# A change to a kernel

A Trainium2 kernel in raw Bass. Each change is traced through the code before it is run; then its result is given, and at the end why.

## The inputs

From the reference program:

~~~python
kernel_name = 'mk_conv_attn_hybrid_d2_conv_nchw128_r2_aab419'
~~~

The reference program's inputs, by name, type and shape:

~~~text
x: float32 [4, 64, 32, 32]
L0_conv_W_in_f: float32 [64, 256]
L0_conv_conv_w_f: float32 [128, 2]
L0_conv_conv_b_f: float32 [128]
L0_conv_W_x_f: float32 [128, 40]
L0_conv_W_dt_f: float32 [8, 128]
L0_conv_b_dt_f: float32 [128]
L0_conv_A_log_f: float32 [128, 16]
L0_conv_D_f: float32 [128]
L0_conv_W_out_f: float32 [128, 64]
L0_conv_W_in_b: float32 [64, 256]
L0_conv_conv_w_b: float32 [128, 2]
L0_conv_conv_b_b: float32 [128]
L0_conv_W_x_b: float32 [128, 40]
L0_conv_W_dt_b: float32 [8, 128]
L0_conv_b_dt_b: float32 [128]
L0_conv_A_log_b: float32 [128, 16]
L0_conv_D_b: float32 [128]
L0_conv_W_out_b: float32 [128, 64]
L0_conv_gn_gamma: float32 [64]
L0_conv_gn_beta: float32 [64]
L1_attn_Wq: float32 [64, 64]
L1_attn_Wk: float32 [64, 64]
L1_attn_Wv: float32 [64, 64]
L1_ffn_sigma: float32 [16]
L1_ffn_phi: float32 [2048, 16]
L1_ffn_M_u: float32 [4, 3, 64, 64]
L1_ffn_M_phi_plus: float32 [4, 16, 64, 64]
L1_ffn_M_phi_minus: float32 [4, 16, 64, 64]
L1_ffn_log_weights: float32 [4]
L1_ffn_gumbel: float32 [4]
~~~

## The kernel

This version passes the check below. Parts that the changes do not touch are left out, as marked.

~~~python
from contextlib import ExitStack
import concourse.bass as bass
from concourse import mybir
F32 = mybir.dt.float32
BF16 = mybir.dt.bfloat16
F32R = mybir.dt.float32r
ALU = mybir.AluOpType
ACT = mybir.ActivationFunctionType
AX = mybir.AxisListType
B = 4
C = 64
L = 1024
H = 512
D = 128
N = 16
R = 8
# ... lines 17 to 19 left out
DIRS = "fb"
DEEP = 4
PAIR = 4
DECAYS = 3
Y_LAG = 3
TILES = L // 128
SPANS = TILES // 2
SPAN = 2 * 128
EXPERTS = 4
# ... lines 29 to 36 left out
PARTS = 3
BC = 2 * N
DT_ROW = PARTS * BC
# ... lines 40 to 48 stand in the diff
        return
    engine.wait_ge(semaphore, count)
class Shared:
    pass
def attention_tensors(nc, ctx):
    def sb(name, shape, dt=F32):
        return ctx.enter_context(nc.sbuf_tensor(name, shape, dt))
    a = Shared()
    a.ident = sb("ident", [128, 128])
# ... lines 58 to 74 left out
def norm_tensors(nc, ctx):
    def sb(name, shape, dt=F32):
        return ctx.enter_context(nc.sbuf_tensor(name, shape, dt))
    g = Shared()
    g.cols = sb("gn_cols", [C, 2])
    g.both = sb("mixed_and_low", [128, L])
    g.mixed = g.both[0:C, :]
# ... lines 82 to 91 left out
def norm_squares(nc, act, g, b, junk, data):
    act.wait_ge(g.mixed_ready, b + 1)
    nc.scalar.activation(junk, data, ACT.Square, scale=GN_COUNT ** -0.5,
                         accum_out=g.sums[:, 1:2]).then_inc(g.squared_ready, 1)
# ... lines 96 to 115 left out
def norm_scale(nc, dve, g, b):
# ... lines 117 to 123 left out
    nc.vector.tensor_scalar(gn[:, 5:6], gn[:, 6:7], g.cols[:, 1:2], None, ALU.add).then_inc(g.ready, 1)
def norm_silu(nc, act, g, b):
    act.wait_ge(g.ready, b + 1)
    nc.scalar.activation(g.mixed[:, :], g.mixed[:, :], ACT.Silu, scale=g.gn[:, 4:5],
                         bias=g.gn[:, 5:6]).then_inc(g.act_ready, 1)
TOKEN_NORM = 5
def center_tokens(nc, dve, semaphore, count, v, cen, sq, small, lo=0, hi=TILES):
    v, cen, sq, small = v[:, lo:hi, :], cen[:, lo:hi, :], sq[:, lo:hi, :], small[:, :, lo:hi]
    def chain(step, instruction):
        instruction.then_inc(semaphore, 1)
        dve.wait_ge(semaphore, count + step)
# ... lines 135 to 139 left out
    nc.vector.tensor_scalar(small[:, 1, :], small[:, 1, :], 1.0 / C, LN_EPS, ALU.mult, ALU.add).then_inc(semaphore, 1)
def mamba_stage(nc, ins, a, g, e, x1):
    with ExitStack() as ctx:
        def sb(name, shape, dt=F32):
            return ctx.enter_context(nc.sbuf_tensor(name, shape, dt))
        def sem(name):
            return ctx.enter_context(nc.semaphore(name))
        x_pair = sb("x_pair", [2 * C, B, L + 1])
        x_flat = x_pair.rearrange("c b t -> c (b t)")
        packed_in = [sb(f"packed_in_{d}", [2 * C, 3, D]) for d in DIRS]
        w_in, taps, w_gate = ([p[:, j, :] for p in packed_in] for j in range(3))
        w_conv = [sb(f"w_conv_{d}", [2 * C, D]) for d in DIRS]
        packed_inner = [sb(f"packed_inner_{d}", [D, DT_ROW + R + C + N + 2]) for d in DIRS]
        w_x = [p[:, 0:DT_ROW + R] for p in packed_inner]
        w_out = [p[:, DT_ROW + R:DT_ROW + R + C] for p in packed_inner]
        a_log = [p[:, DT_ROW + R + C:DT_ROW + R + C + N] for p in packed_inner]
        cols = [p[:, DT_ROW + R + C + N:] for p in packed_inner]
# ... lines 157 to 163 stand in the diff
        bc_rows = nc.dram_tensor("bc_rows", (2, 2 * N, L), F32, kind="Internal").ap()
# ... lines 165 to 173 stand in the diff
        hidden = [sb(f"hidden_{i}", [D, L]) for i in range(DEEP)]
        b_wide = [sb(f"b_wide_{i}", [D, L]) for i in range(BC_DEEP)]
        c_wide = [sb(f"c_wide_{i}", [D, L]) for i in range(BC_DEEP)]
        drive = [sb(f"drive_{i}", [D, L]) for i in range(2)]
        prod = [sb(f"prod_{i}", [D, L]) for i in range(PAIR)]
        mixed = g.mixed
        xn_t = z_raw[0:C, :]
        cen, sq = (soft[:, j * H:(j + 1) * H].rearrange("p (i c) -> p i c", c=C) for j in range(2))
        xn = a.late[:, H:2 * H].rearrange("p (i c) -> p i c", c=C)
        ps_x = ctx.enter_context(nc.psum_tensor("ps_x", [128, L], F32))
        ps_d = ctx.enter_context(nc.psum_tensor("ps_d", [128, L], F32))
        ps_y = ctx.enter_context(nc.psum_tensor("ps_y", [128, L], F32))
        ps_w = ctx.enter_context(nc.psum_tensor("ps_w", [128, L], F32))
        names = """weights_in x_in z_taken consts w_conv_ready a_ready bc_out
# ... lines 188 to 200 stand in the diff
         ) = [sem(name) for name in names.split()]
        first_in = [sem(f"first_in_{d}") for d in DIRS]
        b_in = [sem(f"b_in_{i}") for i in range(BC_DEEP)]
        c_in = [sem(f"c_in_{i}") for i in range(BC_DEEP)]
        FIRST = 16 * 3, 16
        WEIGHTS = 16 * (2 * 3 + 1)
# ... lines 207 to 219 stand in the diff
            return own_states(last).index(s) % DECAYS
        def decay_freed(u, s, last=False):
            at = own_states(last).index(s) - DECAYS
            if at >= 0:
                return N * u + own_states(last)[at] + 1
            return N * (u - 1) + [p for p in own_states(False) if decay_slot(p) == at + DECAYS][-1] + 1
        def halves(t):
            return [t[:, h * H:(h + 1) * H] for h in range(L // H)]
        with nc.Block() as block:
            @block.sync
            def _(sp):
# ... lines 231 to 236 left out
                for i, d in enumerate(DIRS):
# ... lines 238 to 240 left out
                    sp.dma_start(w_dt[i][DT_ROW:DT_ROW + R, :], ins[f"W_dt_{d}"]).then_inc(weights_in, 16)
                    sp.dma_start(w_dt[i][DT_ROW + R:DT_ROW + R + 1, :], ins[f"b_dt_{d}"]).then_inc(weights_in, 16)
                sp.dma_start(g.cols[:, :], ins["gn_cols"]).then_inc(weights_in, 16)
# ... lines 244 to 254 left out
                def store_rows(u, i):
                    sp.wait_ge(dt_low_ready, u + 1)
                    at_least(sp, prod_ready, N * (u - 1))
                    sp.dma_start(bc_rows[i], dt_low[BC_ROW:BC_ROW + 2 * N, :]).then_inc(bc_out, 16)
                def drive_done(u, s):
                    if s in shared(u == 2 * B - 1):
# ... lines 261 to 279 stand in the diff
                        if s == 12 and u < 2 * B - 1:
                            store_rows(u + 1, 1 - i)
# ... lines 282 to 291 left out
            def _(pool):
                zeros = [x_pair[C:, :, 0:1], x_pair[0:C, :, L:], ident[:, :]]
                for i, part in enumerate(zeros):
                    nc.gpsimd.memset(part, 0.0).then_inc(consts, 1)
                    pool.wait_ge(consts, i + 1)
                nc.gpsimd.memset(dt_low[DT_ROW:, :], 1.0).then_inc(consts, 1)
# ... lines 298 to 303 left out
                for i, (part, value) in enumerate(((a.mask[:, :, :, :], 0.0), (a.mask_t[:, :, :, :], 0.0),
                                                   (e.quarter[:, :], 0.25))):
                    nc.gpsimd.memset(part, value).then_inc(a.zeros, 1)
# ... lines 307 to 320 left out
                nc.gpsimd.tensor_tensor(e.sigma4[:, :], e.sigma[:, :], e.quarter[:, :], ALU.pow).then_inc(e.softmax_ready, 1)
                def residual(b):
# ... lines 323 to 332 stand in the diff
                        for s in range(N):
                            n, k = u * N + s, i * N + s
                            pool.wait_ge(hidden_ready, n + 1)
                            pool.wait_ge(c_in[s % BC_DEEP], 16 * (u * (N // BC_DEEP) + s // BC_DEEP + 1))
                            at_least(pool, prod_summed, n - PAIR + 1)
# ... lines 338 to 346 stand in the diff
                                if i == 1 and s == 8:
                                    residual(b - 1)
# ... lines 349 to 351 left out
                            if i == 1 and last and s == 5:
                                pool.wait_ge(ln_step, TOKEN_NORM)
                                nc.gpsimd.tensor_tensor(a.small[:, 2, :], a.small[:, 1, :], a.minus_half[:, :],
# ... lines 355 to 361 stand in the diff
                batch(B - 1, last=True)
            @block.tensor
            def _(pe):
                def project(i, b, w, done, ps=ps_w):
                    for h, out in enumerate(halves(ps)):
                        mm = nc.tensor.matmul(out, w, x_flat[:, bass.ds(b * (L + 1) + i + h * H, H)], start=True, stop=True)
                    mm.then_inc(done, 1)
# ... lines 369 to 375 stand in the diff
                    scanned(u - 1, WIDE_SHARED[0])
                    project(i, b, w_conv[i][:, :], xp_ready)
# ... lines 378 to 384 stand in the diff
                    for h, out in enumerate(halves(ps_w)):
# ... lines 386 to 416 stand in the diff
                    for h, out in enumerate(halves(ps_y)):
                        for i in range(2):
                            mm = nc.tensor.matmul(out[0:C, :], w_out[i], halves(gated[i])[h],
                                                  start=(i == 0), stop=(i == 1))
                    mm.then_inc(out_ready, 1)
                def batch(b, first=False, last=False):
                    for i in range(2):
                        u = 2 * b + i
                        for s in range(N):
                            n, k = u * N + s, i * N + s
                            v, j, bv = u + 1, 1 - i, (b if i == 0 else b + 1)
                            ahead = not (last and i == 1)
# ... lines 429 to 441 stand in the diff
                                        pe.wait_ge(first_in[1], FIRST[1])
                                        pe.wait_ge(w_conv_ready, 2)
                                    if first and i == 1:
                                        pe.wait_ge(x_in, X_LOADS)
# ... lines 446 to 466 stand in the diff
                                                 x1[:, SPAN * delta + parity:SPAN * (delta + 1):2], ident[0:C, 0:C])
                    mm.then_inc(tok_psum, 1)
                def normed():
                    pe.wait_ge(xn_ready, 1)
                    pe.wait_ge(tok_ready, 1)
                    scanned(2 * B - 1, LAST_SHARE[-1])
                    for t in range(TILES):
                        mm = nc.tensor.transpose(ps_w[0:C, t * 128:(t + 1) * 128], xn[:, t, :], ident[:, :])
# ... lines 475 to 487 left out
                def values():
                    pe.wait_ge(k_ready, 1)
                    for t in range(TILES):
                        mm = nc.tensor.matmul(ps_w[:, t * C:(t + 1) * C], xn_t[:, t * 128:(t + 1) * 128], a.wv[:, :],
# ... lines 492 to 497 left out
                project(0, 0, w_conv[0][:, :], xp_ready)
                pe.wait_ge(weights_in, WEIGHTS)
# ... lines 500 to 508 stand in the diff
                batch(B - 1, last=True)
                for k in range(2 * N - Y_LAG, 2 * N):
                    sum_states(2 * N * (B - 1) + k, k)
# ... lines 512 to 514 left out
            def _(act):
                def take_z(u, i, first=False):
                    act.wait_ge(z_ready, u + 1)
                    if not first:
                        at_least(act, gate_ready, u)
# ... lines 520 to 528 stand in the diff
                    nc.scalar.activation(gate[i][:, :], z_raw[:, :], ACT.Silu).then_inc(gate_ready, 1)
                def norm_take(b):
                    act.wait_ge(out_ready, b + 1)
                    at_least(act, g.x1_ready, b)
                    at_least(act, g.rows_out, 16 * b)
                    nc.scalar.activation(mixed[:, :], ps_y[0:C, :], ACT.Copy, accum_out=g.sums[:, 0:1]).then_inc(g.mixed_ready, 1)
                def take_low(u, i):
# ... lines 536 to 538 left out
                    nc.scalar.activation(dt_low[BC_ROW:DT_ROW + R, :], ps_w[BC_ROW:DT_ROW + R, :],
                                         ACT.Copy).then_inc(dt_low_ready, 1)
                def softplus_exp(u, i, first=False, squared=0):
                    act.wait_ge(dt_psum_ready, u + 1)
                    at_least(act, g.squared_ready, squared)
# ... lines 544 to 550 stand in the diff
                    act.wait_ge(exp_ready, u + 2)
                    at_least(act, minus_one_ready, u - 1)
                    nc.scalar.activation(one_plus[:, :], soft[:, :], ACT.Identity, bias=1.0).then_inc(one_plus_ready, 1)
                    act.wait_ge(one_plus_ready, u + 1)
                    if not first:
                        act.wait_ge(gate_ready, u + 1)
                        nc.scalar.activation(z_raw[:, :], one_plus[:, :], ACT.Copy, bias=-1.0).then_inc(minus_one_ready, 1)
                    at_least(act, hidden_ready, N * (u - 1))
                    at_least(act, dtx_ready, u - 1)
                    nc.scalar.activation(dt[i][:, :], one_plus[:, :], ACT.Ln).then_inc(ln_ready, 1)
                def take_dt(u, i):
                    act.wait_ge(dt_summed, u)
                    nc.scalar.activation(dt[i][:, :], ps_w[:, :], ACT.Copy).then_inc(dt_ready, 1)
                def keep_dtx(u):
# ... lines 565 to 570 stand in the diff
                    nc.scalar.activation(decay[decay_slot(s, last)][:, :], dt[i][:, :], ACT.Exp,
                                         scale=a_neg[i][:, s:s + 1]).then_inc(decay_ready, 1)
                def shared_decay_of(u, i, s, taken, count):
                    act.wait_ge(taken, count)
                    nc.scalar.activation((ps_w if s in WIDE_SHARED else ps_d)[:, :], dt[i][:, :], ACT.Exp,
                                         scale=a_neg[i][:, s:s + 1]).then_inc(share_decay, 1)
                def batch(b, first=False, last=False):
                    for i in range(2):
                        u = 2 * b + i
                        v, j = u + 1, 1 - i
                        final = last and i == 1
                        for s in range(N):
# ... lines 583 to 596 stand in the diff
                                if s == 9:
                                    act.wait_ge(xnt_psum, 1)
                                    nc.scalar.activation(xn_t, ps_w[0:C, :], ACT.Copy).then_inc(xnt_ready, 1)
                                if s == 12:
                                    act.wait_ge(q_psum, 1)
                                    nc.scalar.activation(a.q_parts[:, :], ps_w[:, :], ACT.Copy,
                                                         scale=float(C) ** -0.5).then_inc(q_high_ready, 1)
                                if s == 15:
                                    act.wait_ge(k_psum, 1)
                                    nc.scalar.activation(a.k_high[:, :], ps_w[:, :], ACT.Copy).then_inc(k_high_ready, 1)
                                continue
                            if first and i == 0 and s == 1:
                                act.wait_ge(e.w_step, 2)
                                nc.scalar.activation(e.w[:, 2, :], e.w[:, 0, :], ACT.Exp,
                                                     bias=e.w[:, 1, 0:1]).then_inc(e.softmax_ready, 1)
                            if s == 2:
                                take_z(v, j, first=first and i == 0)
                                shared_decay_of(u, i, POOL_STATES[0], hidden_ready, u * N + POOL_STATES[0])
                                shared_decay_of(u, i, WIDE_SHARED[0], z_taken, v)
                            if s == 3:
                                if first and i == 0:
                                    act.wait_ge(z_kept, 1)
                                    nc.scalar.activation(gate[0][:, :], gate[0][:, :], ACT.Silu).then_inc(gate_ready, 1)
                                silu_gate(v, j)
                                if not first:
                                    if i == 0:
# ... lines 623 to 634 stand in the diff
                            if s == 10:
# ... lines 636 to 639 left out
                            if s == N - 1:
# ... lines 641 to 646 stand in the diff
                nc.scalar.preload_act_table_set("natural_log_exp_and_others")
                take_low(0, 0)
                act.wait_ge(a_log_ready, 2)
# ... lines 650 to 655 left out
                nc.scalar.activation(gate[0][:, :], ps_y[:, :], ACT.Copy).then_inc(z_kept, 1)
# ... lines 657 to 659 left out
                act.wait_ge(drive_ready, 1)
                keep_dtx(0)
# ... lines 662 to 667 stand in the diff
                batch(B - 1, last=True)
                norm_take(B - 1)
            @block.vector
            def _(dve):
                def first_dt():
                    dve.wait_ge(exp_ready, 2)
                    nc.vector.scalar_tensor_tensor(out=z_raw[:, :], in0=ps_w[:, :], scalar=0.0, in1=soft[:, :],
                                                   op0=ALU.max, op1=ALU.add).then_inc(sum_step, 1)
                    dve.wait_ge(one_plus_ready, 1)
                    dve.wait_ge(sum_step, 1)
                    nc.vector.scalar_tensor_tensor(out=z_raw[:, :], in0=one_plus[:, :], scalar=-1.0, in1=z_raw[:, :],
                                                   op0=ALU.add, op1=ALU.subtract).then_inc(sum_step, 1)
                    dve.wait_ge(ln_ready, 1)
# ... lines 681 to 702 stand in the diff
                    order = slice(None) if i == 0 else slice(None, None, -1)
                    if s in shared(final):
                        dve.wait_ge(share_decay, shared_before(u, s, final) + 1)
# ... lines 706 to 713 stand in the diff
                def center_x():
                    dve.wait_ge(tok_ready, 1)
                    center_tokens(nc, dve, ln_step, 0, a.tok, cen, sq, a.small)
                def norm_x():
                    dve.wait_ge(ln_rstd, 1)
                    nc.vector.tensor_tensor(xn, cen, a.small[:, 2, :].unsqueeze(2).to_broadcast([128, TILES, C]),
                                            ALU.mult).then_inc(xn_ready, 1)
                def split_q():
                    dve.wait_ge(q_high_ready, 1)
                    nc.vector.scalar_tensor_tensor(out=a.q_parts[C:, :], in0=ps_w[C:, :], scalar=float(C) ** -0.5,
# ... lines 724 to 732 left out
                def take_values():
                    dve.wait_ge(v_psum, 1)
                    nc.vector.tensor_copy(a.v_one[:, :, 0:C], ps_w[:, 0:H].rearrange("p (i c) -> p i c", i=TILES)
                                          ).then_inc(v_ready, 1)
                first_attention = {4: center_x, 6: norm_x, 13: split_q}
                def batch(b, first=False, last=False):
                    for i in range(2):
                        u = 2 * b + i
                        final = last and i == 1
                        if not (first and i == 0):
                            dve.wait_ge(dtx_kept, u + 1)
# ... lines 744 to 753 stand in the diff
                            if s == N - 2 and not final:
# ... lines 755 to 765 left out
                nc.vector.tensor_tensor(w_conv[0][:, :], w_in[0], taps[0], ALU.mult).then_inc(w_conv_ready, 1)
                dve.wait_ge(consts, CONSTS)
                dve.wait_ge(weights_in, WEIGHTS)
                for i in range(2):
                    nc.vector.tensor_scalar(a_log[i], a_log[i], A_LOG_MAX, None, ALU.min).then_inc(a_log_ready, 1)
                dve.wait_ge(first_in[1], FIRST[1])
                nc.vector.tensor_tensor(w_conv[1][:, :], w_in[1], taps[1], ALU.mult).then_inc(w_conv_ready, 1)
                dve.wait_ge(exp_ready, 1)
# ... lines 774 to 781 stand in the diff
                    batch(b)
# ... lines 783 to 787 left out
def attention_stage(nc, ins, a, g, e, x1, x2, u_all, u_high, u_low):
    with ExitStack() as ctx:
        def sb(name, shape, dt=F32):
            return ctx.enter_context(nc.sbuf_tensor(name, shape, dt))
        def sem(name):
            return ctx.enter_context(nc.semaphore(name))
        ident, small = a.ident, a.small
# ... lines 795 to 840 left out
        def halves(t):
            return [t[:, h * H:(h + 1) * H] for h in range(L // H)]
        with nc.Block() as block:
# ... lines 844 to 884 left out
            def _(pe):
# ... lines 886 to 894 left out
                def normed(b):
                    pe.wait_ge(xn_ready, b)
                    at_least(pe, k_ready, b - 1)
                    for i in range(TILES):
                        h, at = divmod(i * 128, H)
# ... lines 900 to 919 left out
                def scores(b, lo, hi):
# ... lines 921 to 923 left out
                    for c in range(lo, hi):
                        i, at, n = pieces[c]
# ... lines 926 to 972 left out
                def turn_back(b, d, rows, back):
                    half, at = divmod(SPAN * d, H)
# ... lines 975 to 981 left out
                def slot(b):
                    ahead, after = b + 1 < B, b + 2 < B
# ... lines 984 to 1049 left out
            def _(act):
# ... lines 1051 to 1105 left out
                def slot(b):
                    ahead, after = b + 1 < B, b + 2 < B
# ... lines 1108 to 1158 left out
            def _(dve):
# ... lines 1160 to 1210 left out
                def reduce(b, lo, hi):
                    for c in range(lo, hi):
                        i, at, n = pieces[c]
# ... lines 1214 to 1234 left out
                def output(b, d):
# ... lines 1236 to 1239 left out
                    for j in range(2):
                        last = nc.vector.scalar_tensor_tensor(out=x2[:, 2 * d + j, b, :], in0=got[:, j, 0:C],
# ... lines 1242 to 1244 left out
                def slot(b):
                    ahead, after = b + 1 < B, b + 2 < B
# ... lines 1247 to 1308 left out
def weight_tensors(nc, ctx):
    def sb(name, shape, dt=F32):
        return ctx.enter_context(nc.sbuf_tensor(name, shape, dt))
# ... lines 1312 to 1326 left out
def expert_tensors(nc, ctx, e):
    def sb(name, shape, dt=F32):
        return ctx.enter_context(nc.sbuf_tensor(name, shape, dt))
# ... lines 1330 to 1352 left out
        for half in (0, C):
# ... lines 1354 to 1358 left out
    for slot in range(2):
# ... lines 1360 to 1375 left out
def expert_weights(nc, dve, e):
# ... lines 1377 to 1388 left out
    at = 8 + EXPERTS - 1
# ... lines 1390 to 1398 left out
        which, i = divmod(j, EXPERTS)
# ... lines 1400 to 1445 left out
HEAD = 128
# ... lines 1447 to 1451 left out
def turn_tokens(nc, att, u_all, q, banks):
    for i in range(TILES):
        bank, at = divmod(128 * (i // 2), 2 * HEAD)
        mm = nc.tensor.transpose(banks[bank].rearrange("p (a i) -> p a i", a=2)[:, i % 2, at:at + 128],
                                 u_all[:, i, 2 * q:2 * q + 2, :].rearrange("p b c -> p (b c)"), att.ident[:, :])
# ... lines 1457 to 1464 left out
def add_out(nc, dst, w_block, data, first=False):
    return nc.tensor.matmul(dst, w_block, data, start=first, stop=True, skip_group_check=True)
def taps_and_residual(nc, att, e, x2, u_t, q):
# ... lines 1468 to 1470 left out
        add_out(nc, dst, w_block, data, first=bank not in cleared)
        cleared.add(bank)
    for a in range(2):
        for tap in range(AR_TAPS):
            parity = (a + tap) % 2
            back = (tap + parity - a) // 2
            def held(lo, hi):
# ... lines 1478 to 1490 left out
def expert_stage(nc, ins, att, e, x2, u_all, u_high, u_low, out):
# ... lines 1492 to 1497 left out
    with ExitStack() as ctx:
        def sb(name, shape, dt=F32):
            return ctx.enter_context(nc.sbuf_tensor(name, shape, dt))
        def sem(name):
            return ctx.enter_context(nc.semaphore(name))
# ... lines 1503 to 1687 left out
def kernel(**inputs):
# ... lines 1689 to 1695 left out
    for d in DIRS:
        w_in, conv_w, w_x = given[f"W_in_{d}"], given[f"conv_w_{d}"], given[f"W_x_{d}"]
# ... lines 1698 to 1721 left out
~~~

## The check

Each version is built for the chip and then run in the instruction-level simulator with its race detector on. The run must end, and the outputs must be finite and agree with the reference within bounds. A version can fail by a data race, a semaphore race, a deadlock, NaN or inf, wrong values, a read of memory that it has not written, or a refusal by the build. The simulator fills memory that was never written with NaN and refuses most reads of bytes that still belong to an earlier tile.

## Change 1, to the kernel above

~~~diff
--- before.py
+++ after.py
@@ -40,9 +40,11 @@
 BC_ROW = DT_ROW - BC
 BC_DEEP = 4
 POOL_STATES = (2, 3, 6, 9, 15)
+TURNED_STATES = (4, 7, 10)
 WIDE_SHARED = POOL_STATES[1:4]
 DRIVE_OF = {2: 0, 3: 1, 6: 0, 9: 1, 15: 0}
 SHARE = len(POOL_STATES)
+TURNED = len(TURNED_STATES)
 SHARE_AHEAD = 3
 def at_least(engine, semaphore, count):
     if isinstance(count, int) and count <= 0:
@@ -157,7 +159,7 @@
         w_dt = [sb(f"w_dt_{d}", [128, D]) for d in DIRS]
         a_neg = [sb(f"a_neg_{d}", [D, N]) for d in DIRS]
         ident = a.ident
-        xc = [sb(f"xc_{d}", [D, L]) for d in DIRS]
+        xc = sb("xc", [D, L])
         gate = [sb(f"gate_{d}", [D, L]) for d in DIRS]
         dt = [sb(f"dt_{d}", [D, L]) for d in DIRS]
         dtx = sb("dtx", [D, L])
@@ -165,9 +167,10 @@
         gated = [sb(f"gated_{d}", [D, L]) for d in DIRS]
         z_raw = sb("z_raw", [D, L])
         soft = sb("soft", [D, L])
-        rectified = sb("rectified", [D, L])
+        dtx_t = sb("dtx_t", [128, TILES, D])
+        drive_t = sb("drive_t", [128, TILES, D])
+        b_t = sb("b_t", [128, TILES, N])
         minus_ident = sb("minus_ident", [128, 128])
-        skip = [sb(f"skip_{d}", [D, D]) for d in DIRS]
         one_plus = a.late[:, 0:L]
         dt_low = g.both
         decay = [sb(f"decay_{i}", [D, L]) for i in range(DECAYS)]
@@ -188,13 +191,15 @@
             decay_ready drive_ready hidden_ready prod_ready prod_summed xp_ready xc_ready
             z_ready gate_ready xdb_ready dt_low_ready
             dt_psum_ready abs_ready exp_ready ln_ready relu_ready dt_ready dtx_ready dtx_kept gated_ready
-            out_ready a_log_ready one_plus_ready minus_one_ready dt_summed share_ready share_decay diag_ready minus_ready z_kept sum_step tok_psum tok_ready ln_step ln_rstd xn_ready
+            out_ready a_log_ready one_plus_ready minus_one_ready dt_summed share_ready share_decay skip_ready minus_ready z_kept sum_step
+            b_turned b_taken dtx_turned dtx_t_ready drive_t_ready drive_turned tok_psum tok_ready ln_step ln_rstd xn_ready
             xnt_psum xnt_ready q_psum q_high_ready q_ready k_psum k_high_ready k_ready v_psum v_ready"""
         (weights_in, x_in, z_taken, consts, w_conv_ready, a_ready, bc_out,
          decay_ready, drive_ready, hidden_ready, prod_ready, prod_summed, xp_ready, xc_ready,
          z_ready, gate_ready, xdb_ready, dt_low_ready,
          dt_psum_ready, abs_ready, exp_ready, ln_ready, relu_ready, dt_ready, dtx_ready, dtx_kept,
-         gated_ready, out_ready, a_log_ready, one_plus_ready, minus_one_ready, dt_summed, share_ready, share_decay, diag_ready, minus_ready, z_kept, sum_step,
+         gated_ready, out_ready, a_log_ready, one_plus_ready, minus_one_ready, dt_summed, share_ready, share_decay, skip_ready, minus_ready, z_kept, sum_step,
+         b_turned, b_taken, dtx_turned, dtx_t_ready, drive_t_ready, drive_turned,
          tok_psum, tok_ready, ln_step,
          ln_rstd, xn_ready, xnt_psum, xnt_ready, q_psum, q_high_ready, q_ready, k_psum, k_high_ready,
          k_ready, v_psum, v_ready,
@@ -207,13 +212,30 @@
         X_LOADS = 16 * 2
         CONSTS = 7
         AHEAD = 2
-        LAST_SHARE = POOL_STATES[2:3]
+        LAST_SHARE = (2, 6)
+        LAST_TURNED = (7,)
         def shared(last):
             return LAST_SHARE if last else POOL_STATES
+        def turned(last):
+            return LAST_TURNED if last else TURNED_STATES
         def driven_before(u, s, last=False):
+            return (N - SHARE - TURNED) * u + s - sum(p < s for p in shared(last) + turned(last))
+        def decayed_before(u, s, last=False):
             return (N - SHARE) * u + s - sum(p < s for p in shared(last))
         def shared_before(u, s, last=False):
             return SHARE * u + sum(p < s for p in shared(last))
+        def turned_before(u, s, last=False):
+            return TURNED * u + sum(p < s for p in turned(last))
+        def spread_order(last):
+            return [(i, s) for i in range(2) for s in range(N) if s not in turned(last and i == 1)]
+        SLOT_ORDER = (0, 1, 2, 3) * 2 + (0, 1, 2) + (0, 1, 2, 3) * 3 + (0, 1, 2)
+        def b_slot(i, s, last):
+            at = spread_order(last).index((i, s))
+            return SLOT_ORDER[at] if at < len(SLOT_ORDER) else at - len(SLOT_ORDER)
+        def b_loads(b, i, s, last):
+            slot = b_slot(i, s, last)
+            rank = sum(b_slot(j, p, last) == slot for j, p in spread_order(last) if (j, p) < (i, s))
+            return 16 * (b * SLOT_ORDER.count(slot) + rank + 1)
         def own_states(last):
             return [s for s in range(N) if s not in shared(last)]
         def decay_slot(s, last=False):
@@ -261,19 +283,23 @@
                         sp.wait_ge(share_ready, shared_before(u, s, u == 2 * B - 1) + 1)
                     else:
                         sp.wait_ge(drive_ready, driven_before(u, s, u == 2 * B - 1) + 1)
+                held = {}
                 def spread(wide, row, done):
                     sp.dma_start(wide[:, :], bass.AP(bc_rows.tensor, row * L, [[0, 128], [1, L]])).then_inc(done, 16)
                 def spread_b(u, i, s):
-                    if u or s >= BC_DEEP:
-                        drive_done(*divmod(u * N + s - BC_DEEP, N))
-                    spread(b_wide[s % BC_DEEP], i * 2 * N + s, b_in[s % BC_DEEP])
+                    slot = b_slot(i, s, u // 2 == B - 1)
+                    if slot in held:
+                        drive_done(*held[slot])
+                    held[slot] = u, s
+                    spread(b_wide[slot], i * 2 * N + s, b_in[slot])
                 def spread_c(u, i, s):
                     at_least(sp, prod_ready, u * N + s - BC_DEEP + 1)
                     spread(c_wide[s % BC_DEEP], i * 2 * N + N + s, c_in[s % BC_DEEP])
                 def unit(u, i):
                     sp.wait_ge(bc_out, 16 * (u + 1))
                     for s in range(N):
-                        spread_b(u, i, s)
+                        if s not in turned(u == 2 * B - 1):
+                            spread_b(u, i, s)
                         if u or s:
                             before, state = divmod(u * N + s - 1, N)
                             spread_c(before, before % 2, state)
@@ -323,10 +349,11 @@
                     pool.wait_ge(g.act_ready, b + 1)
                     nc.gpsimd.tensor_tensor(x1[:, bass.ds(b * L, L)], mixed[:, :], x_flat[0:C, bass.ds(b * (L + 1), L)],
                                             ALU.add).then_inc(g.x1_ready, 1)
-                def share(u, s):
-                    pool.wait_ge(dtx_kept, u + 1)
-                    pool.wait_ge(b_in[s % BC_DEEP], 16 * (u * (N // BC_DEEP) + s // BC_DEEP + 1))
-                    nc.gpsimd.tensor_tensor(drive[DRIVE_OF[s]][:, :], dtx[:, :], b_wide[s % BC_DEEP][:, :], ALU.mult).then_inc(share_ready, 1)
+                def share(b, i, s, last=False):
+                    slot = b_slot(i, s, last)
+                    pool.wait_ge(dtx_kept, 2 * b + i + 1)
+                    pool.wait_ge(b_in[slot], b_loads(b, i, s, last))
+                    nc.gpsimd.tensor_tensor(drive[DRIVE_OF[s]][:, :], dtx[:, :], b_wide[slot][:, :], ALU.mult).then_inc(share_ready, 1)
                 def batch(b, first=False, last=False):
                     for i in range(2):
                         u = 2 * b + i
@@ -338,9 +365,9 @@
                             nc.gpsimd.tensor_tensor(prod[k % PAIR][:, :], hidden[k % DEEP][:, :],
                                                     c_wide[s % BC_DEEP][:, :], ALU.mult).then_inc(prod_ready, 1)
                             if s + SHARE_AHEAD in shared(last and i == 1):
-                                share(u, s + SHARE_AHEAD)
+                                share(b, i, s + SHARE_AHEAD, last)
                             if s + SHARE_AHEAD - N in shared(last and i == 0) and not (last and i == 1):
-                                share(u + 1, s + SHARE_AHEAD - N)
+                                share(b + i, 1 - i, s + SHARE_AHEAD - N, last)
                             if not first:
                                 if i == 0 and s == 12:
                                     norm_rstd(nc, pool, g, a.minus_half, b - 1)
@@ -355,7 +382,7 @@
                                                         ALU.pow).then_inc(ln_rstd, 1)
                 pool.wait_ge(first_in[0], FIRST[0])
                 pool.wait_ge(x_in, X_LOADS)
-                share(0, POOL_STATES[0])
+                share(0, 0, POOL_STATES[0])
                 batch(0, first=True)
                 with pool.Fori(1, B - 1) as b:
                     batch(b)
@@ -369,7 +396,7 @@
                 def scanned(u, s):
                     pe.wait_ge(hidden_ready, N * u + s + 1)
                 def gate_in(u, i, b):
-                    pe.wait_ge(dtx_ready, u)
+                    pe.wait_ge(dtx_t_ready, 2 * u)
                     project(i, b, w_gate[i], z_ready)
                 def conv_in(u, i, b):
                     pe.wait_ge(z_taken, u)
@@ -378,7 +405,7 @@
                 def low_rank(u, i):
                     pe.wait_ge(xc_ready, u + 1)
                     for h, out in enumerate(halves(ps_w)):
-                        mm = nc.tensor.matmul(out[0:DT_ROW + R, :], w_x[i], halves(xc[i])[h], start=True, stop=True)
+                        mm = nc.tensor.matmul(out[0:DT_ROW + R, :], w_x[i], halves(xc)[h], start=True, stop=True)
                     mm.then_inc(xdb_ready, 1)
                 def dt_in(u, i):
                     pe.wait_ge(dt_low_ready, u + 1)
@@ -386,31 +413,46 @@
                         mm = nc.tensor.matmul(out, w_dt[i][DT_ROW:DT_ROW + R + 1, :],
                                               halves(dt_low)[h][DT_ROW:DT_ROW + R + 1, :], start=True, stop=True)
                     mm.then_inc(dt_psum_ready, 1)
-                def add_part(w, part, start=False, stop=False):
+                def add_part(w, part):
                     for h, out in enumerate(halves(ps_w)):
-                        mm = nc.tensor.matmul(out, w[:, :], halves(part)[h], start=start, stop=stop)
+                        mm = nc.tensor.matmul(out, w[:, :], halves(part)[h], start=False, stop=True, skip_group_check=True)
                     return mm
-                def add_rectified(u):
-                    pe.wait_ge(abs_ready, u + 1)
+                def add_exponential(u):
                     pe.wait_ge(relu_ready, u)
-                    add_part(ident, rectified, start=True)
-                def add_exponential(u):
                     pe.wait_ge(exp_ready, u + 2)
                     add_part(ident, soft)
                 def add_logarithm(u, i):
                     pe.wait_ge(minus_one_ready, u)
                     add_part(minus_ident, z_raw)
                     pe.wait_ge(ln_ready, u + 1)
-                    add_part(ident, dt[i], stop=True).then_inc(dt_summed, 1)
-                def skip_in(u, i):
-                    at_least(pe, gated_ready, u)
+                    add_part(ident, dt[i]).then_inc(dt_summed, 1)
+                def turn_dtx(u):
+                    pe.wait_ge(dtx_ready, u + 1)
+                    for t in range(TILES):
+                        mm = nc.tensor.transpose(ps_w[:, t * C:(t + 1) * C], dt_low[BC_ROW:, t * 128:(t + 1) * 128],
+                                                 ident[BC_ROW:, BC_ROW:])
+                    mm.then_inc(b_turned, 1)
+                    pe.wait_ge(dtx_kept, u + 1)
+                    for half in (1, 0):
+                        if half == 0:
+                            pe.wait_ge(b_taken, u + 1)
+                        for t in range(half * SPANS, (half + 1) * SPANS):
+                            mm = nc.tensor.transpose(ps_w[:, t * 128:(t + 1) * 128], dtx[:, t * 128:(t + 1) * 128], ident[:, :])
+                        mm.then_inc(dtx_turned, 1)
+                def turn_drive(u, s, last=False):
+                    scanned(u, s - 2)
+                    for half in range(2):
+                        pe.wait_ge(drive_t_ready, 2 * turned_before(u, s, last) + half + 1)
+                        for t in range(half * SPANS, (half + 1) * SPANS):
+                            mm = nc.tensor.transpose(ps_d[:, t * 128:(t + 1) * 128], drive_t[:, t, :], ident[:, :])
+                    mm.then_inc(drive_turned, 1)
+                def sum_states(n, k, seeded=None):
+                    pe.wait_ge(prod_ready, n + 1)
+                    if seeded is not None:
+                        pe.wait_ge(skip_ready, seeded + 1)
                     for h, out in enumerate(halves(ps_y)):
-                        nc.tensor.matmul(out, skip[i][:, :], halves(xc[i])[h], start=True, stop=False)
-                def sum_states(n, k):
-                    pe.wait_ge(prod_ready, n + 1)
-                    for h, out in enumerate(halves(ps_y)):
-                        mm = nc.tensor.matmul(out, ident[:, :], halves(prod[k % PAIR])[h], start=False,
-                                              stop=(k % N == N - 1))
+                        mm = nc.tensor.matmul(out, ident[:, :], halves(prod[k % PAIR])[h], start=False, stop=True,
+                                              skip_group_check=True)
                     mm.then_inc(prod_summed, 1)
                 def out_product(b):
                     pe.wait_ge(gated_ready, 2 * b + 2)
@@ -429,13 +471,16 @@
                             if s == Y_LAG:
                                 if i == 0 and not first:
                                     out_product(b - 1)
+                                if Y_LAG + 1 in turned(not ahead):
+                                    turn_drive(u, Y_LAG + 1, not ahead)
+                                if i == 0 and not first:
                                     conv_in(v, j, bv)
-                                    pe.wait_ge(g.mixed_ready, b)
-                                skip_in(u, i)
                             if s == 13 and ahead:
                                 add_logarithm(v, j)
                             if not (first and k < Y_LAG):
-                                sum_states(n - Y_LAG, (k - Y_LAG) % (2 * N))
+                                sum_states(n - Y_LAG, (k - Y_LAG) % (2 * N), u if s == Y_LAG else None)
+                            if s > Y_LAG and s + 1 in turned(not ahead):
+                                turn_drive(u, s + 1, not ahead)
                             if ahead:
                                 if s == 2:
                                     if first and i == 0:
@@ -446,21 +491,21 @@
                                     gate_in(v, j, bv)
                                 if s == Y_LAG and (i == 1 or first):
                                     conv_in(v, j, bv)
-                                if s == (7 if i == 1 or first else 5):
+                                if s == (7 if i == 1 or first else 6):
                                     scanned(u, WIDE_SHARED[1])
                                     low_rank(v, j)
                                 if s == 10:
                                     scanned(u, WIDE_SHARED[2])
                                     dt_in(v, j)
-                                if s == 11:
-                                    add_rectified(v)
                                 if s == 12:
                                     add_exponential(v)
+                                if s == N - 1:
+                                    turn_dtx(v)
                             elif s in first_attention:
                                 first_attention[s]()
                 def tokens():
                     pe.wait_ge(g.squared_ready, B - 1)
-                    pe.wait_ge(dtx_ready, 2 * B)
+                    pe.wait_ge(dtx_t_ready, 2 * 2 * B)
                     for t in range(TILES):
                         delta, parity = divmod(t, 2)
                         mm = nc.tensor.transpose(ps_w[:, t * C:(t + 1) * C],
@@ -500,9 +545,8 @@
                 low_rank(0, 0)
                 dt_in(0, 0)
                 project(0, 0, w_gate[0], z_ready, ps=ps_y)
-                pe.wait_ge(diag_ready, 2)
                 pe.wait_ge(minus_ready, 1)
-                pe.wait_ge(z_kept, 1)
+                turn_dtx(0)
                 batch(0, first=True)
                 with pe.Fori(1, B - 1) as b:
                     batch(b)
@@ -520,9 +564,11 @@
                     nc.scalar.activation(z_raw[:, :], ps_w[:, :], ACT.Copy).then_inc(z_taken, 1)
                 def silu_input(u, i):
                     act.wait_ge(xp_ready, u + 1)
-                    at_least(act, dtx_ready, u - 1)
-                    at_least(act, prod_summed, N * (u - 2) + 1)
-                    nc.scalar.activation(xc[i][:, :], ps_w[:, :], ACT.Silu, bias=cols[i][:, 0:1]).then_inc(xc_ready, 1)
+                    at_least(act, dtx_ready, u)
+                    nc.scalar.activation(xc[:, :], ps_w[:, :], ACT.Silu, bias=cols[i][:, 0:1]).then_inc(xc_ready, 1)
+                def skip_in(u, i):
+                    at_least(act, gated_ready, u)
+                    nc.scalar.activation(ps_y[:, :], xc[:, :], ACT.Copy, scale=cols[i][:, 1:2]).then_inc(skip_ready, 1)
                 def silu_gate(u, i):
                     act.wait_ge(z_taken, u)
                     at_least(act, gated_ready, u - 1)
@@ -544,7 +590,7 @@
                     at_least(act, dt_summed, u - 1)
                     nc.scalar.activation(soft[:, :], ps_w[:, :], ACT.Abs).then_inc(abs_ready, 1)
                     if not first:
-                        nc.scalar.activation(rectified[:, :], ps_w[:, :], ACT.Relu).then_inc(relu_ready, 1)
+                        nc.scalar.activation(ps_w[:, :], ps_w[:, :], ACT.Relu).then_inc(relu_ready, 1)
                     act.wait_ge(abs_ready, u + 1)
                     nc.scalar.activation(soft[:, :], soft[:, :], ACT.Exp, scale=-1.0).then_inc(exp_ready, 1)
                 def softplus_ln(u, i, first=False):
@@ -565,6 +611,22 @@
                     act.wait_ge(dtx_ready, u + 1)
                     at_least(act, share_ready, SHARE * u)
                     nc.scalar.activation(dtx[:, :], ps_x[:, :], ACT.Copy).then_inc(dtx_kept, 1)
+                def take_turned(u):
+                    act.wait_ge(b_turned, u + 1)
+                    nc.scalar.activation(b_t[:, :, :], ps_w[:, 0:H].rearrange("p (t c) -> p t c", c=C)[:, :, 0:N],
+                                         ACT.Copy).then_inc(b_taken, 1)
+                    for n, half in enumerate((1, 0)):
+                        act.wait_ge(dtx_turned, 2 * u + n + 1)
+                        nc.scalar.activation(dtx_t[:, half * SPANS:(half + 1) * SPANS, :].rearrange("p t d -> p (t d)"),
+                                             ps_w[:, half * H:(half + 1) * H], ACT.Copy).then_inc(dtx_t_ready, 1)
+                def scale_drive(u, s, last=False):
+                    act.wait_ge(b_taken, u + 1)
+                    act.wait_ge(dtx_t_ready, 2 * u + 2)
+                    at_least(act, drive_turned, turned_before(u, s, last))
+                    for t in range(TILES):
+                        part = nc.scalar.activation(drive_t[:, t, :], dtx_t[:, t, :], ACT.Copy, scale=b_t[:, t, s:s + 1])
+                        if t % SPANS == SPANS - 1:
+                            part.then_inc(drive_t_ready, 1)
                 def decay_of(u, i, s, last=False):
                     act.wait_ge(dt_ready, u + 1)
                     at_least(act, hidden_ready, decay_freed(u, s, last))
@@ -583,14 +645,19 @@
                             t = s + AHEAD
                             if t < N and t not in shared(final):
                                 decay_of(u, i, t, final)
+                            if t in turned(final) and t != TURNED_STATES[0]:
+                                scale_drive(u, t, final)
                             if t == N and not final:
                                 decay_of(v, j, 0, last and i == 0)
                             if final:
+                                if s == 2:
+                                    shared_decay_of(u, i, LAST_SHARE[0], hidden_ready, u * N + LAST_SHARE[0])
                                 if s == 3:
+                                    skip_in(u, i)
                                     act.wait_ge(tok_psum, 1)
                                     nc.scalar.activation(a.tok[:, :, :].rearrange("p i c -> p (i c)"), ps_w[:, 0:H],
                                                          ACT.Copy).then_inc(tok_ready, 1)
-                                    shared_decay_of(u, i, LAST_SHARE[0], tok_ready, 1)
+                                    shared_decay_of(u, i, LAST_SHARE[1], tok_ready, 1)
                                 if s == 6:
                                     norm_silu(nc, act, g, b - 1)
                                     nc.scalar.preload_act_table_set("natural_log_exp_and_others")
@@ -623,12 +690,13 @@
                                         norm_take(b - 1)
                                     else:
                                         norm_silu(nc, act, g, b - 1)
+                                skip_in(u, i)
                                 silu_input(v, j)
                                 nc.scalar.preload_act_table_set("natural_log_exp_and_others")
                             if s == 4:
                                 shared_decay_of(u, i, WIDE_SHARED[1], xc_ready, v + 1)
                             if s == 6 and i == 0 and not first:
-                                norm_squares(nc, act, g, b - 1, rectified[0:C, :], mixed[:, :])
+                                norm_squares(nc, act, g, b - 1, soft[0:C, :], mixed[:, :])
                             if s == 7:
                                 take_low(v, j)
                                 shared_decay_of(u, i, WIDE_SHARED[2], dt_low_ready, v + 1)
@@ -641,6 +709,9 @@
                                 shared_decay_of(u, i, POOL_STATES[4], hidden_ready, u * N + POOL_STATES[4])
                                 keep_dtx(v)
                                 decay_of(v, j, 1, last and i == 0)
+                                take_turned(v)
+                                if TURNED_STATES[0] in turned(last and i == 0):
+                                    scale_drive(v, TURNED_STATES[0], last and i == 0)
                 nc.scalar.preload_act_table_set("silu_and_others")
                 act.wait_ge(weights_in, WEIGHTS)
                 silu_input(0, 0)
@@ -662,6 +733,8 @@
                 act.wait_ge(consts, CONSTS)
                 nc.scalar.activation(a.ident_r[:, :], ident[:, :], ACT.Copy).then_inc(a.idents, 1)
                 nc.scalar.activation(a.ident_bf[:, :], ident[:, :], ACT.Copy).then_inc(a.idents, 1)
+                take_turned(0)
+                scale_drive(0, TURNED_STATES[0])
                 batch(0, first=True)
                 with act.Fori(1, B - 1) as b:
                     batch(b)
@@ -681,22 +754,23 @@
                     dve.wait_ge(sum_step, 2)
                     nc.vector.tensor_tensor(dt[0][:, :], dt[0][:, :], z_raw[:, :], ALU.subtract).then_inc(dt_ready, 1)
                     dve.wait_ge(dt_ready, 1)
-                    nc.vector.tensor_tensor(ps_x[:, :], dt[0][:, :], xc[0][:, :], ALU.mult).then_inc(dtx_ready, 1)
+                    nc.vector.tensor_tensor(ps_x[:, :], dt[0][:, :], xc[:, :], ALU.mult).then_inc(dtx_ready, 1)
                     dve.wait_ge(dtx_ready, 1)
                 def dt_x(u, i):
                     dve.wait_ge(dt_ready, u + 1)
                     dve.wait_ge(dtx_kept, u)
                     dve.wait_ge(drive_ready, driven_before(u - 1, N - 2) + 1)
-                    nc.vector.tensor_tensor(ps_x[:, :], ps_w[:, :], xc[i][:, :], ALU.mult).then_inc(dtx_ready, 1)
+                    nc.vector.tensor_tensor(ps_x[:, :], ps_w[:, :], xc[:, :], ALU.mult).then_inc(dtx_ready, 1)
                 def gate_of(u, i, b):
                     dve.wait_ge(prod_summed, N * (u + 1))
                     dve.wait_ge(gate_ready, u + 1)
                     at_least(dve, out_ready, b if i == 0 else b - 1)
                     nc.vector.tensor_tensor(gated[i][:, :], ps_y[:, :], gate[i][:, :], ALU.mult).then_inc(gated_ready, 1)
-                def drive_step(u, s, final):
-                    at_least(dve, hidden_ready, u * N + s - (s - 1 in shared(final) and s - 1 in WIDE_SHARED))
-                    dve.wait_ge(b_in[s % BC_DEEP], 16 * (u * (N // BC_DEEP) + s // BC_DEEP + 1))
-                    nc.vector.tensor_tensor(ps_d[:, :], ps_x[:, :], b_wide[s % BC_DEEP][:, :], ALU.mult).then_inc(drive_ready, 1)
+                def drive_step(b, i, s, last):
+                    slot = b_slot(i, s, last)
+                    at_least(dve, hidden_ready, (2 * b + i) * N + s)
+                    dve.wait_ge(b_in[slot], b_loads(b, i, s, last))
+                    nc.vector.tensor_tensor(ps_d[:, :], ps_x[:, :], b_wide[slot][:, :], ALU.mult).then_inc(drive_ready, 1)
                 def scan_step(u, i, s, final):
                     n, k = u * N + s, i * N + s
                     at_least(dve, prod_ready, n - DEEP + 1)
@@ -706,8 +780,11 @@
                         dve.wait_ge(share_ready, shared_before(u, s, final) + 1)
                         left, right = (ps_w if s in WIDE_SHARED else ps_d), drive[DRIVE_OF[s]]
                     else:
-                        dve.wait_ge(decay_ready, driven_before(u, s, final) + 1)
-                        dve.wait_ge(drive_ready, driven_before(u, s, final) + 1)
+                        dve.wait_ge(decay_ready, decayed_before(u, s, final) + 1)
+                        if s in turned(final):
+                            dve.wait_ge(drive_turned, turned_before(u, s, final) + 1)
+                        else:
+                            dve.wait_ge(drive_ready, driven_before(u, s, final) + 1)
                         left, right = decay[decay_slot(s, final)], ps_d
                     nc.vector.tensor_tensor_scan(hidden[k % DEEP][:, order], left[:, order], right[:, order], 0.0, ALU.mult,
                                                  ALU.add).then_inc(hidden_ready, 1)
@@ -744,10 +821,8 @@
                         for s in range(N):
                             if first and i == 0 and s == 1:
                                 dve.wait_ge(dtx_kept, 1)
-                            if s in shared(final) and s in WIDE_SHARED:
-                                drive_step(u, s + 1, final)
-                            elif s not in shared(final) and not (s - 1 in shared(final) and s - 1 in WIDE_SHARED):
-                                drive_step(u, s, final)
+                            if s not in shared(final) + turned(final):
+                                drive_step(b, i, s, last)
                             scan_step(u, i, s, final)
                             if s == 1 and not (first and i == 0):
                                 gate_of(u - 1, 1 - i, b)
@@ -774,8 +849,6 @@
                 for i in range(2):
                     nc.vector.tensor_scalar(a_neg[i][:, :], a_neg[i][:, :], -1.0, None, ALU.mult).then_inc(a_ready, 1)
                 nc.vector.tensor_scalar(minus_ident[:, :], ident[:, :], -1.0, None, ALU.mult).then_inc(minus_ready, 1)
-                for i in range(2):
-                    nc.vector.tensor_scalar(skip[i][:, :], ident[:, :], cols[i][:, 1:2], None, ALU.mult).then_inc(diag_ready, 1)
                 first_dt()
                 batch(0, first=True)
                 with dve.Fori(1, B - 1) as b:
~~~

### Trace

1. Inventory, in diff order.
- Constants: TURNED_STATES (4, 7, 10), TURNED = 3.
- Tensors: one `xc`; `rectified` and `skip` gone; `dtx_t`, `drive_t`, `b_t` new.
- Semaphores: `skip_ready`, `b_turned`, `b_taken`, `dtx_turned`, `dtx_t_ready`, `drive_t_ready`, `drive_turned`.
- Counters: LAST_SHARE (2, 6), LAST_TURNED (7,), `driven_before`, `decayed_before`, `b_slot`, `b_loads`.
- SP: `held` replaces the fixed distance of four; turned states are not spread.
- Pool: `share(b, i, s, last)`.
- PE: `turn_dtx`, `turn_drive`; `sum_states` and `add_part` without start; the `mixed_ready`, `z_kept` and `diag_ready` waits go.
- ACT: `skip_in` into ps_y, Relu in place in ps_w, `take_turned`, `scale_drive`, norm junk in `soft`.
- DVE: `drive_step` per own state, `drive_turned` wait.

2. Space per partition. Gone: rectified 4096, one xc 4096, two skips 1024, together 9216. Added: 4096 + 4096 + 512 = 8704. The total shrinks by 512 bytes.

3. B slots. SLOT_ORDER has 8+3+12+3 = 26 entries; a normal batch spreads 13 + 13 = 26. Slot counts are 7, 7, 7, 5. The last batch has 13 + 15 = 28; entries 26 and 27 take slots 0 and 1, last held by entries 23 and 24. `b_loads` gives 16*(b*count + rank + 1). For slot 3 in batch 1, first use: 16*6, after five loads of batch 0. Exact. Each reload waits through `drive_done(*held[slot])`, so no two loads of one slot are in flight. Could `held` go stale in a hardware loop? `u == 2 * B - 1` and `u < 2 * B - 1` in SP treat u as an integer; the driver loop itself is left out.

4. Shares. Pool at s = 15 calls `share(b + i, 1 - i, 2, last)`. From batch B-2, i = 1, `last` is False for a unit of the last batch, but that unit has i = 0 and its order is the same. In the last unit states 2 and 6 both use drive[0]; share 6 is issued at s = 3 after hidden_ready of state 3, so scan 2 has ended.

5. Counts. Own drives per unit: 0, 1, 5, 8, 11, 12, 13, 14, eight. `driven_before(u-1, 14)+1` = 8(u-1)+14-7+1 = 8u. Decays: 11 per unit, and `decay_of` still covers turned states. `drive_t_ready` rises twice per turned state; `turn_drive` waits 2*before+1 and +2. `tokens` waits 2*2*B = 16 = 8 units times two.

6. ps_d. State 2 reads its decay there; `turn_drive(u, 4)` waits `scanned(u, 2)`, and state 3 uses ps_w. State 5 is driven after hidden_ready 5, meaning scan 4 is done. `turn_drive(u, 7)` waits scan 5 (6 is in ps_w), `turn_drive(u, 10)` waits scan 8 (9 is in ps_w). State 15 waits hidden 15. In the last unit 3, 4, 5 are own, 6 is in ps_w, 7 waits scan 5. No overlap found.

7. `turn_dtx`. BC_ROW = 96-32 = 64, so dt_low rows 64 to 127 transpose with ident[64:, 64:] to [128, 64]; eight of them fill bank 0 of ps_w. Rows 96 on were memset, so nothing unwritten is read. Columns 0:N of each block are the B rows. The first dtx half goes to bank 1 while ACT reads bank 0; half 0 waits `b_taken`. ACT then reads bank 1 while PE writes bank 0. `gate_in` waits `dtx_t_ready, 2 * u` before reusing ps_w.

8. Do matmuls without start add onto ACT-written PSUM? The Trainium skill's PSUM page says ACT writes leave has_written alone, and an unflagged matmul adds where the bit is set. On ps_w, `dt_in` with start=True writes 128 partitions and 512 columns in both banks, so the bits are set before Relu. On ps_y, the initial gate projection sets every bit; `out_product` clears and sets again quadrants 0 and 1 over all columns. The seed is added to, not lost.

9. Relu timing. `relu_ready` skips unit 0, so unit u reaches u; `add_exponential` waits u. The in-place read and write use fp32.

10. Order at s = 3 for i = 0. PE: `out_product`, `turn_drive(u, 4)`, `conv_in` (z_taken, scan 3), then `sum_states` with skip_ready u+1. ACT: `take_z` after `gate_in` at PE s = 2, the decays of 2 and 3, `norm_take` on out_ready, then `skip_in`. Its `gated_ready` u comes from `gate_of` at DVE s = 1, which needs products 13 to 15 summed at PE s = 0 to 2. Scan 3 needs product 15 of the unit before, also summed. No cycle. At s = 6 `turn_drive(u, 7)` precedes `low_rank`, whose scan 6 does not depend on it. ACT's `scale_drive` 10 at s = 8 waits the turn of 7, at PE s = 6.

11. Single xc. `silu_input(v)` waits dtx_ready v, so `dt_x` of unit u has read; `low_rank` was seen through xdb_ready; `skip_in` is ahead on ACT. `skip_in` reads xc after a wait on `xc_ready, v + 1` at s = 4 of the unit before.

12. Is write-after-read on ACT ordered? Abs reads ps_w and Relu writes it with no wait; `norm_take` reads ps_y and `skip_in` writes it; `skip_in` reads xc and `silu_input` writes it. The old code often waits on its own semaphore at such places (`z_taken`, `dt_low_ready`). The skill's PSUM page calls the ScalarE queue strict FIFO; its warnings on same-engine hazards concern read-after-write. A later write streams behind an earlier read, so this looks ordered, though the detector's rule is not printed.

13. Reuse of b_t and dtx_t: `take_turned(v)` waits b_turned, issued by PE after it saw the last `drive_t_ready`. The `soft` junk at s = 6 follows `dt_summed`, seen in `take_dt`; `softplus_exp` waits squared_ready. New read-after-write pairs wait on `b_taken` and `dtx_t_ready`.

14. Weighing. Slots, counts, banks and bits agree. The riskiest new access is `skip_in` writing ps_y behind `norm_take`, closed toward PE by `pe.wait_ge(skip_ready, seeded + 1)` and on ACT only by queue order. The likeliest failure is a data race reported there or at Relu. A pass is forecast.

Verdict before the run: it passes the check (chance of passing: 66 in 100).

### Result

The version failed with a data race.

~~~text
RaceCondition: Single-core race (core 0)
WRITE(ps_y) without proper synchronization with prior op READ(ps_y) which is Activation instruction #146, but this WRITE is only synchronized with Activation instructions through #141.
Prior Instruction I-2562 : ACT Activation wait:S[gn_rows_out]>=R[Activation_tmp_2559] out=[dt.float32@mixed_and_low_set:[[1024, 64], [1, 1024]], dt.float32@gn_sums_set:[[2, 64], [1, 1]]] in=[dt.float32@ps_y_set:[[1024, 64], [1, 1024]], 0, 1, 0] func=ActivationFunctionType.Copy  update:S[gn_mixed_ready]++1
Current Instruction I-2564 : ACT Activation wait:S[gated_ready]>=R[Activation_tmp_2521] out=[dt.float32@ps_y_set:[[1024, 128], [1, 1024]]] in=[dt.float32@xc_set:[[1024, 128], [1, 1024]], 0, dt.float32@packed_inner_f_set+185:[[186, 128], [1, 1]], 0] func=ActivationFunctionType.Copy  update:S[skip_ready]++1
~~~

## Trying a fix

Steps 12 and 14 found the place but trusted queue order. `norm_take` (#146) reads ps_y; `skip_in` writes it, covered through #141 only. The write needs `g.mixed_ready` at b. Abs before the in-place Relu, and `skip_in` before `silu_input` on xc, have the same gap.

~~~diff
--- before.py
+++ after.py
@@ -566,4 +566,5 @@
                     act.wait_ge(xp_ready, u + 1)
                     at_least(act, dtx_ready, u)
+                    at_least(act, skip_ready, u)
                     nc.scalar.activation(xc[:, :], ps_w[:, :], ACT.Silu, bias=cols[i][:, 0:1]).then_inc(xc_ready, 1)
                 def skip_in(u, i):
@@ -590,7 +591,7 @@
                     at_least(act, dt_summed, u - 1)
                     nc.scalar.activation(soft[:, :], ps_w[:, :], ACT.Abs).then_inc(abs_ready, 1)
+                    act.wait_ge(abs_ready, u + 1)
                     if not first:
                         nc.scalar.activation(ps_w[:, :], ps_w[:, :], ACT.Relu).then_inc(relu_ready, 1)
-                    act.wait_ge(abs_ready, u + 1)
                     nc.scalar.activation(soft[:, :], soft[:, :], ACT.Exp, scale=-1.0).then_inc(exp_ready, 1)
                 def softplus_ln(u, i, first=False):
@@ -689,4 +690,5 @@
                                     if i == 0:
                                         norm_take(b - 1)
+                                        act.wait_ge(g.mixed_ready, b)
                                     else:
                                         norm_silu(nc, act, g, b - 1)
~~~

`norm_take(b - 1)` raises `g.mixed_ready` to b, `skip_in` of unit u raises `skip_ready` to u + 1, which is the u of the next `silu_input`, and Abs raises `abs_ready` to u + 1. Each wait names an earlier ACT instruction whose own inputs are already due, so none can deadlock. No space is added. The remaining risk is a further race or wrong values in the turned drives or the seeded sums, hidden by the early stop. Chance of passing: 76 in 100.

The patched version stopped with an error in the simulator.

~~~text
RuntimeError: Attempt to update semaphore #200 result_ready_0 but uncleared and last updated by c_in_3
~~~

### A second try, on top of the first

The run shows the ps_y race gone and another fault that it hid. The message says that `result_ready_0` was given number 200, which `c_in_3` had raised and nothing cleared. `mamba_stage` frees its semaphores when its ExitStack closes, `c_in_3` likely first, so a later stage likely spent the last fresh number and took this one. The change replaced `diag_ready` by `skip_ready` and added six names: `b_turned`, `b_taken`, `dtx_turned`, `dtx_t_ready`, `drive_t_ready`, `drive_turned`. A repair has to give back six. PE raises three of them and ACT three, so one semaphore per engine suffices, with 3 + 3 and 3 + 6 increments a unit: four saved. `relu_ready` folds into `abs_ready` and `minus_ready` into `sum_step`, each pair raised by one engine.

~~~diff
--- before.py
+++ after.py
@@ -191,14 +191,14 @@
             decay_ready drive_ready hidden_ready prod_ready prod_summed xp_ready xc_ready
             z_ready gate_ready xdb_ready dt_low_ready
-            dt_psum_ready abs_ready exp_ready ln_ready relu_ready dt_ready dtx_ready dtx_kept gated_ready
-            out_ready a_log_ready one_plus_ready minus_one_ready dt_summed share_ready share_decay skip_ready minus_ready z_kept sum_step
-            b_turned b_taken dtx_turned dtx_t_ready drive_t_ready drive_turned tok_psum tok_ready ln_step ln_rstd xn_ready
+            dt_psum_ready abs_ready exp_ready ln_ready dt_ready dtx_ready dtx_kept gated_ready
+            out_ready a_log_ready one_plus_ready minus_one_ready dt_summed share_ready share_decay skip_ready z_kept sum_step
+            dtx_turned dtx_t_ready tok_psum tok_ready ln_step ln_rstd xn_ready
             xnt_psum xnt_ready q_psum q_high_ready q_ready k_psum k_high_ready k_ready v_psum v_ready"""
         (weights_in, x_in, z_taken, consts, w_conv_ready, a_ready, bc_out,
          decay_ready, drive_ready, hidden_ready, prod_ready, prod_summed, xp_ready, xc_ready,
          z_ready, gate_ready, xdb_ready, dt_low_ready,
-         dt_psum_ready, abs_ready, exp_ready, ln_ready, relu_ready, dt_ready, dtx_ready, dtx_kept,
-         gated_ready, out_ready, a_log_ready, one_plus_ready, minus_one_ready, dt_summed, share_ready, share_decay, skip_ready, minus_ready, z_kept, sum_step,
-         b_turned, b_taken, dtx_turned, dtx_t_ready, drive_t_ready, drive_turned,
+         dt_psum_ready, abs_ready, exp_ready, ln_ready, dt_ready, dtx_ready, dtx_kept,
+         gated_ready, out_ready, a_log_ready, one_plus_ready, minus_one_ready, dt_summed, share_ready, share_decay, skip_ready, z_kept, sum_step,
+         dtx_turned, dtx_t_ready,
          tok_psum, tok_ready, ln_step,
          ln_rstd, xn_ready, xnt_psum, xnt_ready, q_psum, q_high_ready, q_ready, k_psum, k_high_ready,
@@ -397,5 +397,5 @@
                     pe.wait_ge(hidden_ready, N * u + s + 1)
                 def gate_in(u, i, b):
-                    pe.wait_ge(dtx_t_ready, 2 * u)
+                    pe.wait_ge(dtx_t_ready, 9 * u - 6)
                     project(i, b, w_gate[i], z_ready)
                 def conv_in(u, i, b):
@@ -419,5 +419,5 @@
                     return mm
                 def add_exponential(u):
-                    pe.wait_ge(relu_ready, u)
+                    pe.wait_ge(abs_ready, 2 * u + 1)
                     pe.wait_ge(exp_ready, u + 2)
                     add_part(ident, soft)
@@ -432,9 +432,9 @@
                         mm = nc.tensor.transpose(ps_w[:, t * C:(t + 1) * C], dt_low[BC_ROW:, t * 128:(t + 1) * 128],
                                                  ident[BC_ROW:, BC_ROW:])
-                    mm.then_inc(b_turned, 1)
+                    mm.then_inc(dtx_turned, 1)
                     pe.wait_ge(dtx_kept, u + 1)
                     for half in (1, 0):
                         if half == 0:
-                            pe.wait_ge(b_taken, u + 1)
+                            pe.wait_ge(dtx_t_ready, 9 * u + 1)
                         for t in range(half * SPANS, (half + 1) * SPANS):
                             mm = nc.tensor.transpose(ps_w[:, t * 128:(t + 1) * 128], dtx[:, t * 128:(t + 1) * 128], ident[:, :])
@@ -443,8 +443,8 @@
                     scanned(u, s - 2)
                     for half in range(2):
-                        pe.wait_ge(drive_t_ready, 2 * turned_before(u, s, last) + half + 1)
+                        pe.wait_ge(dtx_t_ready, 3 * (u + 1) + 2 * turned_before(u, s, last) + half + 1)
                         for t in range(half * SPANS, (half + 1) * SPANS):
                             mm = nc.tensor.transpose(ps_d[:, t * 128:(t + 1) * 128], drive_t[:, t, :], ident[:, :])
-                    mm.then_inc(drive_turned, 1)
+                    mm.then_inc(dtx_turned, 1)
                 def sum_states(n, k, seeded=None):
                     pe.wait_ge(prod_ready, n + 1)
@@ -506,5 +506,5 @@
                 def tokens():
                     pe.wait_ge(g.squared_ready, B - 1)
-                    pe.wait_ge(dtx_t_ready, 2 * 2 * B)
+                    pe.wait_ge(dtx_t_ready, 9 * (2 * B - 1) + 3)
                     for t in range(TILES):
                         delta, parity = divmod(t, 2)
@@ -546,5 +546,5 @@
                 dt_in(0, 0)
                 project(0, 0, w_gate[0], z_ready, ps=ps_y)
-                pe.wait_ge(minus_ready, 1)
+                pe.wait_ge(sum_step, 1)
                 turn_dtx(0)
                 batch(0, first=True)
@@ -591,7 +591,7 @@
                     at_least(act, dt_summed, u - 1)
                     nc.scalar.activation(soft[:, :], ps_w[:, :], ACT.Abs).then_inc(abs_ready, 1)
-                    act.wait_ge(abs_ready, u + 1)
+                    act.wait_ge(abs_ready, 1 if first else 2 * u)
                     if not first:
-                        nc.scalar.activation(ps_w[:, :], ps_w[:, :], ACT.Relu).then_inc(relu_ready, 1)
+                        nc.scalar.activation(ps_w[:, :], ps_w[:, :], ACT.Relu).then_inc(abs_ready, 1)
                     nc.scalar.activation(soft[:, :], soft[:, :], ACT.Exp, scale=-1.0).then_inc(exp_ready, 1)
                 def softplus_ln(u, i, first=False):
@@ -614,19 +614,18 @@
                     nc.scalar.activation(dtx[:, :], ps_x[:, :], ACT.Copy).then_inc(dtx_kept, 1)
                 def take_turned(u):
-                    act.wait_ge(b_turned, u + 1)
+                    act.wait_ge(dtx_turned, 6 * u + 1)
                     nc.scalar.activation(b_t[:, :, :], ps_w[:, 0:H].rearrange("p (t c) -> p t c", c=C)[:, :, 0:N],
-                                         ACT.Copy).then_inc(b_taken, 1)
+                                         ACT.Copy).then_inc(dtx_t_ready, 1)
                     for n, half in enumerate((1, 0)):
-                        act.wait_ge(dtx_turned, 2 * u + n + 1)
+                        act.wait_ge(dtx_turned, 6 * u + n + 2)
                         nc.scalar.activation(dtx_t[:, half * SPANS:(half + 1) * SPANS, :].rearrange("p t d -> p (t d)"),
                                              ps_w[:, half * H:(half + 1) * H], ACT.Copy).then_inc(dtx_t_ready, 1)
                 def scale_drive(u, s, last=False):
-                    act.wait_ge(b_taken, u + 1)
-                    act.wait_ge(dtx_t_ready, 2 * u + 2)
-                    at_least(act, drive_turned, turned_before(u, s, last))
+                    act.wait_ge(dtx_t_ready, 9 * u + 3)
+                    act.wait_ge(dtx_turned, 3 * (u + 1) + turned_before(u, s, last))
                     for t in range(TILES):
                         part = nc.scalar.activation(drive_t[:, t, :], dtx_t[:, t, :], ACT.Copy, scale=b_t[:, t, s:s + 1])
                         if t % SPANS == SPANS - 1:
-                            part.then_inc(drive_t_ready, 1)
+                            part.then_inc(dtx_t_ready, 1)
                 def decay_of(u, i, s, last=False):
                     act.wait_ge(dt_ready, u + 1)
@@ -750,9 +749,9 @@
                                                    op0=ALU.max, op1=ALU.add).then_inc(sum_step, 1)
                     dve.wait_ge(one_plus_ready, 1)
-                    dve.wait_ge(sum_step, 1)
+                    dve.wait_ge(sum_step, 2)
                     nc.vector.scalar_tensor_tensor(out=z_raw[:, :], in0=one_plus[:, :], scalar=-1.0, in1=z_raw[:, :],
                                                    op0=ALU.add, op1=ALU.subtract).then_inc(sum_step, 1)
                     dve.wait_ge(ln_ready, 1)
-                    dve.wait_ge(sum_step, 2)
+                    dve.wait_ge(sum_step, 3)
                     nc.vector.tensor_tensor(dt[0][:, :], dt[0][:, :], z_raw[:, :], ALU.subtract).then_inc(dt_ready, 1)
                     dve.wait_ge(dt_ready, 1)
@@ -785,5 +784,5 @@
                         dve.wait_ge(decay_ready, decayed_before(u, s, final) + 1)
                         if s in turned(final):
-                            dve.wait_ge(drive_turned, turned_before(u, s, final) + 1)
+                            dve.wait_ge(dtx_turned, 3 * (u + 1) + turned_before(u, s, final) + 1)
                         else:
                             dve.wait_ge(drive_ready, driven_before(u, s, final) + 1)
@@ -851,5 +850,5 @@
                 for i in range(2):
                     nc.vector.tensor_scalar(a_neg[i][:, :], a_neg[i][:, :], -1.0, None, ALU.mult).then_inc(a_ready, 1)
-                nc.vector.tensor_scalar(minus_ident[:, :], ident[:, :], -1.0, None, ALU.mult).then_inc(minus_ready, 1)
+                nc.vector.tensor_scalar(minus_ident[:, :], ident[:, :], -1.0, None, ALU.mult).then_inc(sum_step, 1)
                 first_dt()
                 batch(0, first=True)
~~~

The stage is back at the number of semaphores of the passing version, so the later stages should again find fresh ones. PE raises `dtx_turned` three times for a unit's turns and then once per turned drive; ACT raises `dtx_t_ready` three times and then six, in the same order that the waits count. The risks are a left-out line that uses `relu_ready` or `minus_ready`, a recount error, and wrong values that the stop had hidden. Chance of passing: 77 in 100.

The patched version passed the check.

The runs confirm that the ps_y race is gone and that fewer semaphores clear the refusal; the patched version was not run on a chip. The patch cures both faults and keeps the turned drives. "A repair has to give back six" is unproven: six restores the old total. The order of reuse was a guess at unprinted allocation. The xc wait was not tested alone. The first try's "have the same gap" is too wide for xc: the gap was there only for i = 0 after the first batch. In the other units that run `silu_input(v, j)`, `conv_in` follows `sum_states`, which waits for `skip_ready`, so `xp_ready` already orders the write after the read.

## Why change 1 failed

The race rule comes from the first message: this checker does not take a place in the same queue as synchronization between a read by one ACT instruction and a write by a later ACT instruction that does not itself read those bytes. Before the change PE seeded ps_y behind `pe.wait_ge(g.mixed_ready, b)`. The change moved the seed to ACT and removed that wait. What remained, `at_least(act, gated_ready, u)`, orders DVE's read of ps_y and says nothing of `norm_take`.

The second rule comes from the second message: a semaphore number that an earlier owner raised may not be updated under a new name until it is cleared. The change's net six additional semaphores in `mamba_stage` set this off. With the old total restored, the check passed; how numbers are handed out is not printed.

Whether a chip is harmed by the race is unclear. The Trainium skill's PSUM page calls ScalarE's queue strict FIFO and its ScalarE page says back-to-back ACTIVATEs overlap by about 93 ns. The same-engine hazards measured for VectorE and ScalarE are reads after writes, and they do not settle a write after a read.

The trace in hindsight. Step 12 went wrong. It found the exact pair, "`norm_take` reads ps_y and `skip_in` writes it", and then closed it with "this looks ordered", taking strict FIFO issue as completion. Step 1 had listed the lost `mixed_ready` wait, but no step asked what it had protected. Step 14 did name this pair, together with Relu, as the likeliest failure, yet forecast a pass.

Step 11 leaned on the same assumption for xc: "`skip_in` is ahead on ACT". The patched version puts waits at that place and between Abs and Relu. Whether the checker would have reported the xc pair was not run.

Step 1 also listed the new semaphores, and step 2 added up the bytes, but no step counted semaphores against what the later stages still need. That was the second fault. The space sum, slot counts and drive counts in steps 2, 3 and 5 recount correctly.

To carry over. When a write moves from one engine to another, list every wait that guarded it and confirm each earlier reader still has one. That includes a reader on the new engine itself, since this checker did not accept queue order for that pair. Count added semaphores over the whole kernel as well as added bytes.
